# A change to a kernel

A Trainium2 kernel in Tile for eight cores. Each change is traced through the code before it is run; then its result is given, and at the end why.

## The inputs

From the reference program:

~~~python
kernel_name = 'mk_decoder_preln_d1_seqx_r8_921ffb'
~~~

The reference program's inputs, by name, type and shape, before any split over the cores:

~~~text
x: bfloat16 [16, 256, 128]
ctx_1024: bfloat16 [16, 1601, 128]
L0_attn_Wq: bfloat16 [128, 128]
L0_attn_bq: bfloat16 [128]
L0_attn_Wk: bfloat16 [128, 128]
L0_attn_bk: bfloat16 [128]
L0_attn_Wv: bfloat16 [128, 128]
L0_attn_bv: bfloat16 [128]
L0_attn_Wo: bfloat16 [128, 128]
L0_attn_bo: bfloat16 [128]
L0_xattn_prefix_k: bfloat16 [10, 128]
L0_xattn_prefix_v: bfloat16 [10, 128]
L0_ffn_wg: bfloat16 [64, 128]
L0_ffn_shared_w1: bfloat16 [768, 128]
L0_ffn_shared_w2: bfloat16 [128, 384]
L0_ffn_expert_w1: bfloat16 [64, 768, 128]
L0_ffn_expert_w2: bfloat16 [64, 128, 384]
~~~

## The kernel

This version passes the check below.

~~~python
from contextlib import ExitStack
import numpy as np
import ml_dtypes
from concourse import mybir
import concourse.bass as bass
from concourse.kernels.custom_comms.mesh import (
    tile_mesh_allgather_device,
    tile_mesh_alltoall_device,
)
BF = mybir.dt.bfloat16
F16 = mybir.dt.float16
F32 = mybir.dt.float32
I16 = mybir.dt.int16
I32 = mybir.dt.int32
ALU = mybir.AluOpType
ACT = mybir.ActivationFunctionType
AX = mybir.AxisListType
RG = [list(range(8))]
SHARD = ("core_a", "core_b", "hbm")
CAP = 160
def input_shard_spec():
    return {
        "x": (SHARD, None, None),
        "ctx_1024": (SHARD, None, None),
        "L0_ffn_expert_w1": (SHARD, None, None),
        "L0_ffn_expert_w2": (SHARD, None, None),
    }
def _consts():
    P = np.arange(128)
    ident = np.eye(128)
    upper = (P[:, None] <= P[None, :]).astype(np.float32)
    e, t = P // 32, P % 32
    same = e[:, None] == e[None, :]
    strict = (same & (t[:, None] < t[None, :])).astype(np.float32)
    incl = (same & (t[:, None] <= t[None, :])).astype(np.float32)
    causal = np.where(P[None, :] <= P[:, None], 0.0, -1e30)
    ones = np.ones((128, 128))
    tile128 = (t * 128.0 + 256.0)[:, None]
    cb = np.concatenate([ident, causal, ones, upper, strict, incl, tile128, tile128], 1)
    inv = 1.0 / 10000.0 ** (np.arange(0, 128, 2, dtype=np.float32) / 128)
    fr = np.repeat(np.arange(256, dtype=np.float32)[:, None] * inv[None], 2, -1)
    cos, sin = np.cos(fr).T, np.sin(fr).T
    sin = sin * np.where(P % 2 == 0, -1.0, 1.0)[:, None]
    ch = np.concatenate([cos, sin], 1)
    s = np.tile(P[:, None], (1, 5)).astype(np.float32)
    s[:, 4] = 128 + P % 32
    cf = np.concatenate([s, (e * 160.0)[:, None], (e[:, None] == np.arange(4)[None, :]) * 1.0], 1)
    return cb.astype(ml_dtypes.bfloat16), ch.astype(np.float16), cf.astype(np.float32)
def kernel(tc, ins, outs):
    E = mybir.EngineType
    with tc.manual_schedule(engines={E.DVE, E.PE, E.Activation}):
        _kernel(tc, ins, outs)
def _kernel(tc, ins, outs):
    E = mybir.EngineType
    nc = tc.nc
    out = outs[0]
    g = lambda n: ins["L0_" + n]
    x, ctx = ins["x"], ins["ctx_1024"]
    cb_np, ch_np, cf_np = _consts()
    cb_d = nc.inline_tensor(cb_np, name="cb_const")
    ch_d = nc.inline_tensor(ch_np, name="ch_const")
    cf_d = nc.inline_tensor(cf_np, name="cf_const")
    xall = nc.dram_tensor("xall", [4352, 192], F16)
    nc.scalar.preload_act_table_set("natural_log_exp_and_others")
    pid = nc.vector.partition_id()
    es = ExitStack()
    per = es.enter_context(tc.sbuf_pool(name="per", bufs=1))
    pre_cm = tc.sbuf_pool(name="pre", bufs=1)
    pre = pre_cm.__enter__()
    sp, aq, pq = nc.sync.dma_start, nc.scalar.dma_start, nc.gpsimd.dma_start
    V, S, T = nc.vector, nc.scalar, nc.tensor
    eps = per.tile([128, 1], F32, name="eps")
    scr = per.tile([128, 1], F32, name="scr")
    ident16 = per.tile([128, 128], F16, name="ident16")
    xb = per.tile([128, 2, 2, 128], BF, name="xb")
    ch = per.tile([128, 512], F16, name="ch")
    cb = per.tile([128, cb_np.shape[1]], BF, name="cb")
    cf = per.tile([128, cf_np.shape[1]], F32, name="cf")
    wq = per.tile([128, 4, 128], BF, name="wqkvo")
    wsw = per.tile([128, 2, 128], BF, name="wsw")
    bc = per.tile([128, 8], BF, name="bc")
    bcf = per.tile([128, 4], F32, name="bcf")
    bor = per.tile([1, 128], BF, name="bor")
    zrow = per.tile([1, 192], F16, name="zrow")
    va = [pre.tile([128, 13, 129], BF, name=f"va{b}") for b in range(2)]
    kl = [pre.tile([128, 128], BF, name=f"kl{b}") for b in range(2)]
    wgn = pre.tile([64, 128], BF, name="wgn")
    w1n = per.tile([128, 9, 2, 3, 128], BF, name="w1n")
    w2n = per.tile([128, 9, 384], BF, name="w2n")
    V.memset(eps[:], 1e-5)
    for b in range(2):
        V.memset(va[b][:, :, 128:129], 1.0)
    nc.gpsimd.memset(ident16[:], 0.0)
    nc.gpsimd.affine_select(
        out=ident16[:], in_=ident16[:], compare_op=ALU.not_equal, fill=1.0, base=0, pattern=[[-1, 128]], channel_multiplier=1)
    sp(out=xb[:, 0], in_=x[0, :, :].rearrange("(t p) c -> p t c", p=128))
    aq(out=wq[:, 0, :], in_=g("attn_Wq")[:, :])
    aq(out=wq[:, 1, :], in_=g("attn_Wk")[:, :])
    sp(out=xb[:, 1], in_=x[1, :, :].rearrange("(t p) c -> p t c", p=128))
    col = lambda n: g(n)[:].rearrange("(p o) -> p o", o=1)
    for i, n in enumerate(["attn_bq", "attn_bk"]):
        pq(out=bc[:, i : i + 1], in_=col(n))
        src = g(n)[:].rearrange("(p two) -> two p", two=2)
        dst = bc[:, 2 + i : 3 + i].rearrange("(p two) o -> two p o", two=2)
        for j in range(2):
            pq(out=dst[j], in_=src[1 - j].rearrange("(p o) -> p o", o=1))
    sp(out=ch[:], in_=ch_d[:, :])
    aq(out=wq[:, 2, :], in_=g("attn_Wv")[:, :])
    sp(out=cb[:], in_=cb_d[:, :])
    aq(out=wq[:, 3, :], in_=g("attn_Wo")[:, :])
    pq(out=bc[:, 4:5], in_=col("attn_bv"))
    pq(out=bor[:], in_=g("attn_bo")[:].rearrange("(o p) -> o p", o=1))
    for b in range(2):
        sp(out=va[b][0:65, 12, 0:128], in_=ctx[b, 1536:1601, :])
        sp(out=kl[b][0:65, :], in_=ctx[b, 1536:1601, :])
    for b in range(2):
        sp(out=va[b][:, 0:12, 0:128], in_=ctx[b, 0:1536, :].rearrange("(p j) c -> p j c", j=12))
        pq(out=kl[b][65:75, :], in_=g("xattn_prefix_k")[:, :])
        pq(out=va[b][65:75, 12, 0:128], in_=g("xattn_prefix_v")[:, :])
    sp(out=wgn[:], in_=g("ffn_wg")[:, :])
    sp(out=cf[:], in_=cf_d[:, :])
    sp(out=w1n[:, 8], in_=g("ffn_shared_w1")[:, :].rearrange("(a p f) h -> p a f h", a=2, p=128))
    sp(out=w2n[:, 8], in_=g("ffn_shared_w2")[:, :])
    for e in (0, 2, 4, 6, 1, 3, 5, 7):
        sp(out=w1n[:, e], in_=g("ffn_expert_w1")[e, :, :].rearrange("(a p f) h -> p a f h", a=2, p=128))
        if e == 0:
            sp(out=w2n[:, 0:8], in_=g("ffn_expert_w2")[:, :, :].rearrange("e h f -> h e f"))
    cosT, sinT = ch[:, 0:256], ch[:, 256:512]
    ident, causal, ones, upper, strict, incl = (cb[:, i * 128 : i * 128 + 128] for i in range(6))
    tile128 = cb[:, 768:770]
    s_k = lambda k: cf[:, k : k + 1]
    off160 = cf[:, 5:6]
    sel4 = cf[:, 6:10]
    M = per.tile([128, 2, 129], BF, name="M")
    iota_t = per.tile([128, 4096], I16, name="iota_t")
    iota_j = per.tile([128, 640], I16, name="iota_j")
    nc.gpsimd.memset(zrow[:], 0.0)
    pq(out=xall[128:129, :], in_=zrow[:])
    ps1_cm = tc.psum_pool(name="ps1", bufs=1)
    ps = ps1_cm.__enter__()
    NB = dict(S=3, B=2, C=1, T=2)
    def bk(tag, shape, dt=F32, name="bk"):
        return ps.tile(shape, dt, name=name, tag=tag, bufs=NB[tag])
    class Norm:
        def __init__(self, src, dst, name):
            n = len(src)
            self.src, self.dst, self.n = src, dst, n
            self.st = per.tile([128, n, 6], F32, name=name + "st")
            self.mv = per.tile([128, n, 2], F32, name=name + "mv")
            self.rs = per.tile([128, 2, n], F32, name=name + "rs")
        def stats(self, t):
            V.bn_stats(self.st[:, t, :], self.src[t])
            V.bn_aggr(self.mv[:, t, :], self.st[:, t, :])
        def rstd(self):
            S.activation(self.rs[:, 0, :], self.mv[:, :, 1], ACT.Ln, bias=eps[:])
            S.activation(self.rs[:, 1, :], self.rs[:, 0, :], ACT.Exp, scale=-0.5)
        def apply(self, t):
            V.tensor_scalar(
                out=self.dst[t], in0=self.src[t], scalar1=self.mv[:, t, 0:1], scalar2=self.rs[:, 1, t : t + 1],
                op0=ALU.subtract, op1=ALU.mult)
        def front(self):
            for t in range(self.n):
                V.bn_stats(self.st[:, t, :], self.src[t])
            for t in range(self.n):
                V.bn_aggr(self.mv[:, t, :], self.st[:, t, :])
            self.rstd()
        def back(self):
            for t in range(self.n):
                self.apply(t)
    kT = [pre.tile([128, 13 * 128], BF, name=f"kT{b}") for b in range(2)]
    wT = per.tile([128, 81 * 128], BF, name="wT")
    eidx = [8, 0, 2, 4, 6, 1, 3, 5, 7]
    w1T = lambda e, i: wT[:, (eidx.index(e) * 9 + i) * 128 : (eidx.index(e) * 9 + i + 1) * 128]
    w2T = lambda e, f: w1T(e, 6 + f)
    blocks = []
    for b in range(2):
        for j in range(13):
            if j < 12:
                blocks.append((kT[b], j * 128, va[b][:, j, 0:128], 128))
            else:
                blocks.append((kT[b], j * 128, kl[b][0:75, :], 75))
    for n, e in enumerate(eidx):
        for i in range(9):
            src = w1n[:, e, i // 3, i % 3, :] if i < 6 else w2n[:, e, :].rearrange("h (p f) -> h f p", f=3)[:, i - 6, :]
            blocks.append((wT, (n * 9 + i) * 128, src, 128))
    units = []
    for bl in blocks:
        if units and units[-1][0][0] is bl[0] and len(units[-1]) < 8:
            units[-1].append(bl)
        else:
            units.append([bl])
    pend = []
    def flush(eng):
        if pend:
            dst, o, w, tp = pend.pop()
            if eng is S:
                S.copy(dst[:, o : o + w], tp[:, 0:w])
            else:
                V.tensor_copy(dst[:, o : o + w], tp[:, 0:w])
    def fill(engs, alloc=None):
        for c in engs:
            flush(S if c == "S" else V)
            if units:
                u = units.pop(0)
                tp = alloc("XY"[len(units) % 2], [128, 1024], BF, "tp") if alloc else bk("T", [128, 1024], BF, "tp")
                w = 0
                for dst, o, src, kk in u:
                    T.transpose(tp[:, w : w + kk], src, ident[0:kk, 0:kk])
                    w += kk
                pend.append((u[0][0], u[0][1], w, tp))
    B2 = range(2)
    h1 = pre.tile([128, 4, 128], F16, name="h1")
    l1 = [Norm([xb[:, b, t, :] for t in B2], [h1[:, 2 * b + t, :] for t in B2], f"l1{b}") for b in B2]
    for b in B2:
        l1[b].front()
    d, s = (v.rearrange("p i (c two) -> p i c two", two=2) for v in (wsw[:], wq[:, 0:2, :]))
    S.copy(d[:, :, :, 0], s[:, :, :, 1])
    S.copy(d[:, :, :, 1], s[:, :, :, 0])
    for b in B2:
        l1[b].back()
    V.tensor_copy(bcf[:], bc[:, 0:4])
    hT = pre.tile([128, 512], F16, name="hT")
    for b in B2:
        hp = bk("CB"[b], [128, 256], F16, "hp")
        for t in B2:
            T.transpose(hp[:, t * 128 : (t + 1) * 128], h1[:, 2 * b + t, :], ident16[:])
        S.copy(hT[:, b * 256 : b * 256 + 256], hp[:])
    scale = 1.0 / float(np.sqrt(np.float32(128.0)))
    ra = [pre.tile([128, 2, 256], F16, name=f"ra{b}") for b in B2]
    rb = [pre.tile([128, 2, 256], F16, name=f"rb{b}") for b in B2]
    v = pre.tile([128, 4, 128], F16, name="v")
    pqu, pqs = {}, {}
    def rope_pe(b):
        o = slice(b * 256, b * 256 + 256)
        pqu[b], pqs[b] = bk("S", [128, 2, 256], F32, "pqu"), bk("SB"[b], [128, 2, 256], F32, "pqs")
        for dst, w in ((pqs[b], wsw), (pqu[b], wq)):
            for i in B2:
                T.matmul(dst[:, i, :], w[:, i, :], hT[:, o], start=True, stop=True)
        for i in B2:
            S.activation(ra[b][:, i, :], pqu[b][:, i, :], ACT.Identity, bias=bcf[:, i : i + 1])
    def rope_sin(b, i):
        V.scalar_tensor_tensor(
            out=rb[b][:, i, :], in0=pqs[b][:, i, :], scalar=bcf[:, 2 + i : 3 + i], in1=sinT, op0=ALU.add, op1=ALU.mult)
    def rope_cos(b):
        V.tensor_tensor(out=ra[b][:], in0=ra[b][:], in1=cosT.unsqueeze(1).to_broadcast([128, 2, 256]), op=ALU.mult)
    def rope_add(b):
        V.tensor_tensor(out=ra[b][:], in0=ra[b][:], in1=rb[b][:], op=ALU.add)
    def value():
        pv = bk("T", [128, 4, 128], F32, "pv")
        for t in range(4):
            T.matmul(pv[:, t, :], hT[:, t * 128 : (t + 1) * 128], wq[:, 2, :], start=True, stop=True)
        S.copy(v[:], pv[:])
    rope_pe(0)
    rope_pe(1)
    value()
    nc.gpsimd.tensor_copy(M[:, :, 128], tile128)
    nc.gpsimd.iota(iota_j[:, 0:512], pattern=[[160, 4], [1, 128]], base=0, channel_multiplier=0)
    nc.gpsimd.iota(iota_j[:, 512:640], pattern=[[160, 4], [1, 32]], base=128, channel_multiplier=0)
    for c in range(8):
        nc.gpsimd.iota(iota_t[:, c * 512 : c * 512 + 512], pattern=[[1, 512]], base=256 + c * 512, channel_multiplier=0)
    crow = pre.tile([128, 128], F32, name="crow")
    xc = pre.tile([128, 4, 128], F32, name="xc")
    def const_row():
        cps = bk("C", [128, 128], F32, "cps")
        T.matmul(cps[:], bc[:, 4:5].to_broadcast([128, 128]), wq[:, 3, :], start=True, stop=False)
        T.matmul(cps[:], ones[0:1, :], bor[:], start=False, stop=True)
        S.copy(crow[:], cps[:])
        for t in range(4):
            nc.gpsimd.tensor_tensor(out=xc[:, t, :], in0=xb[:, t // 2, t % 2, :], in1=crow[:], op=ALU.add)
    sums = per.tile([128, 2, 4], F32, name="sums")
    nm = per.tile([128, 2, 4], F32, name="nm")
    pr = [pre.tile([128, 384], F16, name=f"pr{b}") for b in B2]
    pT = [pre.tile([128, 384], F16, name=f"pT{b}") for b in B2]
    oT = [pre.tile([128, 256], F16, name=f"oT{b}") for b in B2]
    x1 = [per.tile([128, 2, 128], F32, name=f"x1_{b}") for b in B2]
    sc = {}
    hq = [pre.tile([128, 2, 128], F16, name=f"hq{b}") for b in B2]
    l2 = [Norm([x1[b][:, t, :] for t in B2], [hq[b][:, t, :] for t in B2], f"l2{b}") for b in B2]
    qT = [pre.tile([128, 256], F16, name=f"qT{b}") for b in B2]
    sls = (slice(0, 128), slice(128, 384))
    def scores(b):
        q, k = ra[b][:, 0, :], ra[b][:, 1, :]
        sc[b] = bk("B", [128, 384], F32, f"sc{b}")
        T.matmul(sc[b][:, 0:128], q[:, 0:128], k[:, 0:128], start=True, stop=False)
        T.matmul(sc[b][:, 0:128], ident, causal, start=False, stop=True)
        T.matmul(sc[b][:, 128:384], q[:, 128:256], k[:], start=True, stop=False)
        T.matmul(sc[b][:, 256:384], ident, causal, start=False, stop=True)
    def soft(b):
        for t, sl in enumerate(sls):
            V.tensor_reduce(out=nm[:, 0, 2 * b + t : 2 * b + t + 1], in_=sc[b][:, sl], axis=AX.X, op=ALU.max)
        V.tensor_scalar(
            out=nm[:, 1, 2 * b : 2 * b + 2], in0=nm[:, 0, 2 * b : 2 * b + 2], scalar1=-scale, scalar2=None, op0=ALU.mult)
        for t, sl in enumerate(sls):
            i = 2 * b + t
            S.activation(
                pr[b][:, sl], sc[b][:, sl], ACT.Exp, bias=nm[:, 1, i : i + 1], scale=scale, accum_out=sums[:, 0, i : i + 1])
    def ptrans(b):
        ptp = bk("S", [128, 384], F16, "ptp")
        for j in range(3):
            T.transpose(ptp[:, j * 128 : (j + 1) * 128], pr[b][:, j * 128 : (j + 1) * 128], ident16[:])
        V.tensor_copy(pT[b][:], ptp[:])
    def pvmul(b):
        op = bk("S", [128, 256], F32, "op")
        T.matmul(op[:], v[:, 2 * b, :], pT[b][:, 0:256], start=True, stop=False)
        T.matmul(op[:, 128:256], v[:, 2 * b + 1, :], pT[b][:, 256:384], start=False, stop=True)
        S.copy(oT[b][:], op[:])
        V.reciprocal(sums[:, 1, 2 * b : 2 * b + 2], sums[:, 0, 2 * b : 2 * b + 2])
    def oproj(b):
        pw = bk("S", [128, 2, 128], F32, "pw")
        for t in B2:
            T.matmul(pw[:, t, :], oT[b][:, t * 128 : (t + 1) * 128], wq[:, 3, :], start=True, stop=True)
        for t in B2:
            V.scalar_tensor_tensor(
                out=x1[b][:, t, :], in0=pw[:, t, :], scalar=sums[:, 1, 2 * b + t : 2 * b + t + 1], in1=xc[:, 2 * b + t, :],
                op0=ALU.mult, op1=ALU.add)
        l2[b].front()
    def query(b):
        l2[b].back()
        hp = bk("CB"[b], [128, 256], F16, "hp2")
        for t in B2:
            T.transpose(hp[:, t * 128 : (t + 1) * 128], hq[b][:, t, :], ident16[:])
        S.copy(qT[b][:], hp[:])
    rope_sin(0, 0)
    rope_sin(0, 1)
    rope_cos(0)
    rope_add(0)
    scores(0)
    fill("S")
    rope_sin(1, 0)
    rope_sin(1, 1)
    soft(0)
    rope_cos(1)
    rope_add(1)
    fill("S")
    scores(1)
    const_row()
    ptrans(0)
    soft(1)
    pvmul(0)
    ptrans(1)
    fill("S")
    oproj(0)
    pvmul(1)
    fill("S")
    query(0)
    oproj(1)
    fill("S")
    x2 = [per.tile([128, 2, 128], F32, name=f"x2_{b}") for b in B2]
    x2h = [per.tile([128, 2, 128], F16, name=f"x2h_{b}") for b in B2]
    dg = pre.tile([128, 4, 128], BF, name="dg")
    mx = per.tile([128, 4, 5], F32, name="mx")
    rd = per.tile([128, 4], F32, name="rd")
    xp = [pre.tile([128, 13, 128], F16, name=f"xp{u}") for u in range(4)]
    qu = lambda u: qT[u // 2][:, (u % 2) * 128 : (u % 2 + 1) * 128]
    po = {}
    sqt = {}
    def sq_pe(u, c):
        n = min(512, 1611 - c * 512)
        sqt[u, c] = bk("S", [128, 512], F32, "sq")
        T.matmul(sqt[u, c][:, 0:n], qu(u), kT[u // 2][:, c * 512 : c * 512 + n], start=True, stop=True)
    def sq_max(u, c):
        V.reduce_max(mx[:, u, c : c + 1], sqt[u, c][:, 0 : min(512, 1611 - c * 512)], axis=AX.X)
    def sq_end(u):
        V.tensor_reduce(out=mx[:, u, 4:5], in_=mx[:, u, 0:4], axis=AX.X, op=ALU.max, negate=True)
        V.tensor_scalar(out=dg[:, u, :], in0=ident, scalar1=mx[:, u, 4:5], scalar2=None, op0=ALU.mult)
    def sq(u, c):
        sq_pe(u, c)
        sq_max(u, c)
        if c == 3:
            sq_end(u)
    def sT(u, gi):
        j0 = gi * 4
        n = min(4, 13 - j0)
        kk = 128 if gi < 3 else 75
        s_ = bk("B", [128, 4, 128], F32, "sT")
        for j in range(j0, j0 + n):
            T.matmul(s_[0:kk, j - j0, :], kT[u // 2][:, j * 128 : j * 128 + kk], qu(u), start=True, stop=False)
            T.matmul(s_[0:kk, j - j0, :], ones[:, 0:kk], dg[:, u, :], start=False, stop=True)
        S.activation(xp[u][0:kk, j0 : j0 + n, :], s_[0:kk, 0:n, :], ACT.Exp)
    def pvx(u, gi):
        if gi == 0:
            po[u] = bk("C", [128, 129], F32, "po")
        j0 = gi * 4
        for j in range(j0, min(j0 + 4, 13)):
            kk = 128 if j < 12 else 75
            T.matmul(po[u][:], xp[u][0:kk, j, :], va[u // 2][0:kk, j, :], start=(j == 0), stop=(j == 12))
    def x2u(u):
        b, t = u // 2, u % 2
        V.reciprocal(rd[:, u : u + 1], po[u][:, 128:129])
        V.scalar_tensor_tensor(
            out=x2[b][:, t, :], in0=po[u][:, 0:128], scalar=rd[:, u : u + 1], in1=x1[b][:, t, :], op0=ALU.mult, op1=ALU.add)
    xs = per.tile([128, 4, 192], F16, name="xs")
    hT3 = per.tile([128, 512], F16, name="hT3")
    mk = per.tile([128, 4, 64], BF, name="mk")
    wgT = per.tile([128, 64], BF, name="wgT")
    x2T = per.tile([128, 512], F16, name="x2T")
    m8 = per.tile([128, 4, 8], F32, name="m8")
    nmx = per.tile([128, 4], F32, name="nmx")
    rep = per.tile([128, 4, 64], F32, name="rep")
    ex = per.tile([128, 4, 64], F32, name="ex")
    e8 = per.tile([128, 4, 8], F32, name="e8")
    den = per.tile([128, 2, 4], F32, name="den")
    l3 = [Norm([x2[b][:, t, :] for t in B2], [xs[:, 2 * b + t, 0:128] for t in B2], f"l3{b}") for b in B2]
    lp = {}
    def gate_pe(b):
        hp = bk("S", [128, 256], F16, "hp3")
        for t in B2:
            T.transpose(hp[:, t * 128 : (t + 1) * 128], xs[:, 2 * b + t, 0:128], ident16[:])
        S.copy(hT3[:, b * 256 : b * 256 + 256], hp[:])
    def gate_lp(b):
        lp[b] = bk("S", [128, 2, 64], F32, "lp")
        for t in B2:
            o = b * 256 + t * 128
            T.matmul(lp[b][:, t, :], hT3[:, o : o + 128], wgT[:], start=True, stop=True)
    def top8(b):
        r = slice(2 * b, 2 * b + 2)
        for t in B2:
            V.max(m8[:, 2 * b + t, :], lp[b][:, t, :])
        for t in B2:
            V.match_replace(rep[:, 2 * b + t, :], m8[:, 2 * b + t, :], lp[b][:, t, :], -3.0e38)
        V.tensor_tensor(out=mk[:, r, :], in0=rep[:, r, :], in1=lp[b][:], op=ALU.is_lt)
        V.tensor_scalar(out=nmx[:, r], in0=m8[:, r, 0], scalar1=-1.0, scalar2=None, op0=ALU.mult)
    def gexp(b):
        for t in B2:
            i = 2 * b + t
            S.activation(e8[:, i, :], m8[:, i, :], ACT.Exp, bias=nmx[:, i : i + 1], accum_out=den[:, 0, i : i + 1])
            S.activation(ex[:, i, :], lp[b][:, t, :], ACT.Exp, bias=nmx[:, i : i + 1])
    def gw(b):
        r = slice(2 * b, 2 * b + 2)
        V.tensor_scalar(out=den[:, 0, r], in0=den[:, 0, r], scalar1=1.1920929e-07, scalar2=None, op0=ALU.max)
        V.reciprocal(den[:, 1, r], den[:, 0, r])
        V.tensor_tensor(out=ex[:, r, :], in0=ex[:, r, :], in1=mk[:, r, :], op=ALU.mult)
        V.tensor_tensor(
            out=xs[:, r, 128:192], in0=ex[:, r, :], in1=den[:, 1, r].unsqueeze(2).to_broadcast([128, 2, 64]), op=ALU.mult)
    xv = xall[256:4352, :].rearrange("(r b t p) c -> b r t p c", r=8, b=2, t=2)
    def publish(b):
        tile_mesh_allgather_device(
            tc, xv[b], xs[:, 2 * b : 2 * b + 2, :], "R p t c -> S R t p c", replica_groups=RG, stream=f"h{b}")
    for c in range(4):
        sq_pe(0, c)
        sq_max(0, c)
        if c == 1:
            query(1)
    sq_end(0)
    for c in range(4):
        sq(1, c)
    fill("S")
    for gi in range(4):
        sT(0, gi)
        sq(2, gi)
    fill("S")
    for gi in range(4):
        sT(1, gi)
        if gi < 2:
            pvx(0, 2 * gi)
            pvx(0, 2 * gi + 1)
        if gi == 1:
            x2u(0)
        sq(3, gi)
    fill("S")
    tpg = bk("T", [128, 64], BF, "tpg")
    T.transpose(tpg[:], wgn[:], ident[0:64, 0:64])
    for gi in range(4):
        sT(2, gi)
        if gi < 2:
            pvx(1, 2 * gi)
            pvx(1, 2 * gi + 1)
        if gi == 1:
            x2u(1)
            l3[0].stats(0)
            l3[0].stats(1)
    l3[0].rstd()
    sT(3, 0)
    S.copy(wgT[:], tpg[:])
    l3[0].back()
    sT(3, 1)
    for gi in range(2):
        pvx(2, gi)
    gate_pe(0)
    sT(3, 2)
    for gi in range(2, 4):
        pvx(2, gi)
    sT(3, 3)
    gate_lp(0)
    x2u(2)
    l3[1].stats(0)
    top8(0)
    for gi in range(4):
        pvx(3, gi)
    gexp(0)
    fill("S")
    x2u(3)
    l3[1].stats(1)
    l3[1].rstd()
    gw(0)
    publish(0)
    l3[1].back()
    fill("S")
    gate_pe(1)
    gate_lp(1)
    fill("S")
    top8(1)
    snd = per.tile([128, 2, 128], BF, name="snd")
    cp = bk("S", [128, 2, 128], F32, "cp")
    for gg in B2:
        lm = mk[:].rearrange("p t (e g) -> p (t e) g", g=2)[:, :, gg]
        T.matmul(cp[:, gg, :], lm, upper, start=True, stop=True)
    V.tensor_copy(snd[:], cp[:])
    with tc.collective(replica_groups=RG, shared_outs=[M[:]], sems=1, stream="m") as cc:
        (recv,) = cc.sems
        inc = 0
        for gg in B2:
            inc += cc.remote_dma_broadcast_einops(
                M[:, gg, 0:128], snd[:, gg, :], remote_sem=recv, rearrange="R (t S e) f -> S (e R t) f", sizes=dict(t=4, e=4))
        cc.wait_inc(recv, inc, acquire=[M[:]])
    gexp(1)
    gw(1)
    publish(1)
    nc.scalar.activation(scr[:], eps[:], ACT.Silu)
    for b in B2:
        nc.gpsimd.tensor_copy(x2h[b][:], x2[b][:])
    fill("SS")
    flush(S)
    ps1_cm.__exit__(None, None, None)
    pre_cm.__exit__(None, None, None)
    ps2 = es.enter_context(tc.psum_pool(name="ps2", bufs=1, reuse_waits="tile"))
    moe = es.enter_context(tc.sbuf_pool(name="moe", bufs=1, reuse_waits="tile"))
    NB2 = dict(Q=4, U=2, X=1, Y=1)
    def b2(tag, shape, dt=F32, name="b2"):
        return ps2.tile(shape, dt, name=name, tag=tag, bufs=NB2[tag])
    gs = moe.tile([128, 3, 512], BF, name="gs")
    rng = moe.tile([128, 2, 2], F32, name="rng")
    H = [moe.tile([128, 2, 640], BF, name=f"H{gg}") for gg in B2]
    idf = moe.tile([128, 10], F32, name="idf")
    idi = moe.tile([128, 10], I32, name="idi")
    wsl = moe.tile([128, 10], F32, name="wsl")
    ST = moe.tile([128, 12, 2, 1024], BF, name="ST")
    xg = moe.tile([128, 10, 192], F16, name="xg")
    XT = [moe.tile([128, 4, 160], F16, name=f"XT{gg}") for gg in B2]
    GT = [moe.tile([128, 3, 4, 160], BF, name=f"GT{gg}") for gg in B2]
    Yw = moe.tile([128, 10, 128], BF, name="Yw")
    sup = {}
    def shared_up(f):
        a, c = b2("U", [128, 512], name="sa"), b2("U", [128, 512], name="sc2")
        T.matmul(c[:], w1T(8, 3 + f), hT3[:], start=True, stop=True)
        T.matmul(a[:], w1T(8, f), hT3[:], start=True, stop=True)
        sl = moe.tile([128, 512], BF, name="sl", bufs=2)
        S.activation(sl[:], c[:], ACT.Silu)
        sup[f] = a, sl
    def shared_mul(f):
        V.tensor_tensor(out=gs[:, f, :], in0=sup[f][0][:], in1=sup[f][1][:], op=ALU.mult)
    bp = b2("Y", [128, 2, 2], name="bp")
    T.matmul(bp[:, 0, :], strict, M[:, :, 127], start=True, stop=True)
    T.matmul(bp[:, 1, :], incl, M[:, :, 127], start=True, stop=True)
    V.tensor_scalar(out=rng[:], in0=bp[:], scalar1=float(CAP), scalar2=off160, op0=ALU.min, op1=ALU.add)
    G = {}
    def masks(gg):
        V.tensor_scalar(out=H[gg][:, 0, :], in0=iota_j[:], scalar1=rng[:, 0, gg : gg + 1], scalar2=None, op0=ALU.is_ge)
        V.tensor_scalar(
            out=H[gg][:, 1, :], in0=iota_j[:], scalar1=rng[:, 1, gg : gg + 1], scalar2=-1.0, op0=ALU.is_ge, op1=ALU.mult)
        V.tensor_scalar(
            out=M[:, gg, 0:128], in0=M[:, gg, 0:128], scalar1=bp[:, 0, gg : gg + 1], scalar2=255.0, op0=ALU.add, op1=ALU.min)
    def gmul(n):
        gg, k = done[n]
        G[n] = b2("Q", [128, 129], name="G")
        for h in B2:
            T.matmul(G[n][:], H[gg][:, h, k * 128 : (k + 1) * 128], M[:, gg, :], start=(h == 0), stop=(h == 1))
    def slots(n):
        gg, k = done[n]
        kk = gg * 5 + k
        jk = moe.tile([128, 128], BF, name="jk", bufs=2)
        V.tensor_scalar(
            out=jk[:], in0=G[n][:, 0:128], scalar1=s_k(k), scalar2=G[n][:, 128:129], op0=ALU.is_le, op1=ALU.add,
            accum_out=idf[:, kk : kk + 1])
        V.tensor_copy(idi[:, kk : kk + 1], idf[:, kk : kk + 1])
        nc.gpsimd.indirect_dma_start(
            xg[:, kk, :], None, xall[:, :], bass.IndirectOffsetOnAxis(ap=idi[:, kk : kk + 1], axis=0))
    stv = iota_t[:].rearrange("p (h c i f) -> p h i c f", h=2, c=4, i=2)
    stx = lambda kk, hi: kk if not hi else 10 + kk // 5
    def onehot(kk, i, hi=0, at=None):
        V.tensor_scalar(
            out=ST[:, stx(kk, hi) if at is None else at, i, :].rearrange("p (c f) -> p c f", c=4), in0=stv[:, hi, i],
            scalar1=idf[:, kk : kk + 1], scalar2=None, op0=ALU.is_equal)
    def weight(n):
        gg, k = done[n]
        kk = gg * 5 + k
        if k < 4:
            V.tensor_copy(wsl[:, kk : kk + 1], xg[:, kk, bass.ds(pid * 8 + (128 + 2 * k + gg), 1)])
        else:
            jw = moe.tile([128, 4], F32, name="jw", bufs=2)
            wv = moe.tile([128, 8], F32, name="wv", bufs=2)
            V.tensor_copy(wv[:], xg[:, kk, bass.ds(pid * 8 + 128, 8)])
            V.scalar_tensor_tensor(
                out=jw[:], in0=wv[:].rearrange("p (k g) -> p k g", g=2)[:, :, gg], scalar=1.0, in1=sel4, op0=ALU.mult, op1=ALU.mult,
                accum_out=wsl[:, kk : kk + 1])
    def xpose(n):
        gg, k = done[n]
        kk = gg * 5 + k
        xq = b2("X", [128, 128], F16, "xq")
        T.transpose(xq[:], xg[:, kk, 0:128], ident16[:])
        if k < 4:
            S.copy(XT[gg][:, k, 0:128], xq[:])
        else:
            S.copy(XT[gg][:, :, 128:160], xq[:].rearrange("p (e s) -> p e s", e=4))
    def up(n):
        gg, k = done[n]
        e = k * 2 + gg
        c, a = b2("U", [128, 3, 160], name="ec"), b2("U", [128, 3, 160], name="ea")
        for f in range(3):
            T.matmul(c[:, f, :], w1T(e, 3 + f), XT[gg][:, k, :], start=True, stop=True)
        for f in range(3):
            T.matmul(a[:, f, :], w1T(e, f), XT[gg][:, k, :], start=True, stop=True)
        sl = moe.tile([128, 3, 160], BF, name="sle", bufs=2)
        S.activation(sl[:], c[:], ACT.Silu)
        V.tensor_tensor(out=GT[gg][:, :, k, :], in0=a[:], in1=sl[:], op=ALU.mult)
    def down(n):
        gg, k = done[n]
        kk = gg * 5 + k
        y = b2("Y", [128, 128], name="y")
        if k < 4:
            for f in range(3):
                T.matmul(y[:], GT[gg][:, f, k, 0:128], w2T(k * 2 + gg, f), start=(f == 0), stop=(f == 2))
        else:
            for kq in range(4):
                for f in range(3):
                    T.matmul(
                        y[32 * kq : 32 * kq + 32, :], GT[gg][:, f, kq, 128:160], w2T(kq * 2 + gg, f),
                        start=(f == 0), stop=(f == 2), tile_position=(0, 32 * kq))
        S.activation(Yw[:, kk, :], y[:], ACT.Copy, scale=wsl[:, kk : kk + 1])
    done = [(0, 4), (0, 0), (0, 1), (0, 2), (0, 3), (1, 4), (1, 0), (1, 1), (1, 2), (1, 3)]
    KK = [gg * 5 + k for gg, k in done]
    accs = {}
    def comb(i, hi, n, start, stop, tag="Q", at=None):
        for h in B2:
            qi = (i, hi, h)
            if start:
                accs[qi] = b2(tag[h % len(tag)], [128, 512], name="acc")
            T.matmul(
                accs[qi][:], Yw[:, KK[n], :], ST[:, stx(KK[n], hi) if at is None else at, i, h * 512 : h * 512 + 512],
                start=start, stop=stop)
    so = [moe.tile([128, 8, 256], BF, name=f"so{i}") for i in B2]
    def evac(i, hi, h, eng):
        dst = so[i][:, 4 * hi + 2 * h : 4 * hi + 2 * h + 2, :].rearrange("p c f -> p (c f)")
        if eng is S:
            S.copy(dst, accs[i, hi, h][:])
        else:
            V.tensor_copy(dst, accs[i, hi, h][:])
    masks(0)
    for n in range(4):
        gmul(n)
    slots(0)
    gmul(4)
    slots(1)
    shared_up(0)
    fill("S", b2)
    slots(2)
    masks(1)
    gmul(5)
    gmul(6)
    slots(3)
    gmul(7)
    slots(4)
    shared_mul(0)
    gmul(8)
    slots(5)
    gmul(9)
    fill("S", b2)
    shared_up(1)
    fill("S", b2)
    slots(6)
    shared_mul(1)
    slots(7)
    slots(8)
    shared_up(2)
    while units or pend:
        fill("S", b2)
    slots(9)
    shared_mul(2)
    for b in B2:
        xt = b2("XY"[b], [128, 256], F16, "xt")
        for t in B2:
            T.transpose(xt[:, t * 128 : (t + 1) * 128], x2h[b][:, t, :], ident16[:])
        S.copy(x2T[:, b * 256 : b * 256 + 256], xt[:])
    fl = moe.tile([128, 2, 4], BF, name="fl")
    fi = moe.tile([1, 9], I32, name="fi")
    V.tensor_scalar(
        out=fl[:], in0=idf[:].rearrange("p (g k) -> p g k", k=5)[:, :, 0:4], scalar1=2303.5, scalar2=None, op0=ALU.is_gt)
    def flags():
        fp_ = b2("Y", [1, 8], name="flp")
        T.matmul(fp_[:], ones[:, 0:1], fl[:].rearrange("p g k -> p (g k)"), start=True, stop=True)
        V.tensor_copy(fi[:, 0:8], fp_[:])
        with nc.allow_low_precision("counts up to 1024"):
            V.tensor_reduce(out=fi[:, 8:9], in_=fp_[:], axis=AX.X, op=ALU.add)
        return nc.values_load(
            fi[0:1, 8:9], engines=[E.PE, E.DVE], min_val=0, max_val=1024, skip_runtime_bounds_check_because="a count")
    order = [1, 2, 3, 4, 0, 6, 7, 8, 9, 5]
    ready, low = [], [[], []]
    def step_down(n):
        weight(n)
        down(n)
        ready.append(n)
    def step_comb(i, n):
        comb(i, 0, n, not low[i], len(low[i]) == 9)
        low[i].append(n)
    def hot(n):
        for i in B2:
            onehot(KK[n], i)
    xpose(0)
    xpose(1)
    hot(1)
    up(1)
    xpose(2)
    flag = flags()
    up(2)
    hot(2)
    xpose(3)
    step_down(1)
    for n in (3, 4, 6, 7, 8, 9):
        up(n)
        hot(n)
        if n == 4:
            xpose(5)
        if n < 9:
            xpose(6 if n == 4 else n + 1)
        old = list(ready)
        ready.clear()
        for m in old:
            step_comb(0, m)
            step_comb(1, m)
        if n == 6:
            step_down(4)
            hot(0)
            step_down(0)
        else:
            step_down(n - 1)
    hot(5)
    for i in B2:
        for n in (0, 5):
            onehot(KK[n], i, 1)
    old = list(ready)
    for m in old:
        step_comb(0, m)
    step_down(9)
    step_down(5)
    for m in old:
        step_comb(1, m)
    comb(0, 1, 0, True, False, "U")
    step_comb(0, 9)
    step_comb(0, 5)
    comb(0, 1, 5, False, True, "U")
    def rare(i):
        with tc.If(flag > 0):
            for n in range(1, 10):
                if n != 5:
                    onehot(KK[n], i, 1, KK[n])
                    comb(i, 1, n, False, True, at=KK[n])
    def finish(i):
        rare(i)
        for hi in B2:
            evac(i, hi, 0, S)
            evac(i, hi, 1, V)
        ri = moe.tile([128, 8, 256], BF, name=f"ri{i}")
        tile_mesh_alltoall_device(tc, ri[:], so[i][:], replica_groups=RG, stream=f"a{i}")
        return ri
    def total(i, ri):
        fo = moe.tile([128, 2, 128], BF, name=f"fo{i}")
        fp = [b2("U", [128, 128], name="fp") for t in B2]
        for t in B2:
            tok = bass.ds(i * 256 + t, 128, step=2)
            for f in range(3):
                T.matmul(fp[t][:], gs[:, f, tok], w2T(8, f), start=(f == 0), stop=False)
            T.matmul(fp[t][:], x2T[:, tok], ident16[:], start=False, stop=False)
        for t in B2:
            for r in range(8):
                T.matmul(fp[t][:], ri[:, r, bass.ds(t, 128, step=2)], ident, start=False, stop=(r == 7))
        S.copy(fo[:, 0, :], fp[0][:])
        V.tensor_copy(fo[:, 1, :], fp[1][:])
        og = moe.tile([128, 8, 256], BF, name=f"og{i}")
        tile_mesh_allgather_device(
            tc, og[:], fo[:].rearrange("p t c -> p (t c)"), "R p f -> S p R f", replica_groups=RG, stream=f"o{i}")
        nc.sync.dma_start(out=out[:, :, :].rearrange("(r b) (p t) c -> b p r (t c)", b=2, t=2)[i], in_=og[:])
    ri0 = finish(0)
    step_comb(1, 9)
    step_comb(1, 5)
    for m in (0, 5):
        comb(1, 1, m, m == 0, m == 5, "XY")
    ri1 = finish(1)
    total(0, ri0)
    total(1, ri1)
    es.close()
~~~

## The check

Each version is built for the chip and then run in the instruction-level simulator with its race detector on. The run must end, and the outputs must be finite and agree with the reference within bounds. A version can fail by a data race, a semaphore race, a deadlock, NaN or inf, wrong values, a read of memory that it has not written, or a refusal by the build. The simulator fills memory that was never written with NaN and refuses most reads of bytes that still belong to an earlier tile. Tile gives a tile its slot at its first write; tiles of one tag take their slots in the order in which the code first writes them, while other ready work may be reordered; a deadlock over slots is found when the kernel is built.

## Change 1, to the kernel above

~~~diff
--- before.py
+++ after.py
@@ -519,7 +519,7 @@
     nc.scalar.activation(scr[:], eps[:], ACT.Silu)
     for b in B2:
         nc.gpsimd.tensor_copy(x2h[b][:], x2[b][:])
-    fill("SS")
+    fill("S")
     flush(S)
     ps1_cm.__exit__(None, None, None)
     pre_cm.__exit__(None, None, None)
@@ -539,16 +539,14 @@
     XT = [moe.tile([128, 4, 160], F16, name=f"XT{gg}") for gg in B2]
     GT = [moe.tile([128, 3, 4, 160], BF, name=f"GT{gg}") for gg in B2]
     Yw = moe.tile([128, 10, 128], BF, name="Yw")
-    sup = {}
+    sa = moe.tile([128, 3, 512], BF, name="sa")
+    sl3 = moe.tile([128, 3, 512], BF, name="sl3")
     def shared_up(f):
-        a, c = b2("U", [128, 512], name="sa"), b2("U", [128, 512], name="sc2")
+        a, c = b2("U", [128, 512], name="pa"), b2("U", [128, 512], name="pc")
         T.matmul(c[:], w1T(8, 3 + f), hT3[:], start=True, stop=True)
         T.matmul(a[:], w1T(8, f), hT3[:], start=True, stop=True)
-        sl = moe.tile([128, 512], BF, name="sl", bufs=2)
-        S.activation(sl[:], c[:], ACT.Silu)
-        sup[f] = a, sl
-    def shared_mul(f):
-        V.tensor_tensor(out=gs[:, f, :], in0=sup[f][0][:], in1=sup[f][1][:], op=ALU.mult)
+        S.activation(sl3[:, f, :], c[:], ACT.Silu)
+        S.copy(sa[:, f, :], a[:])
     bp = b2("Y", [128, 2, 2], name="bp")
     T.matmul(bp[:, 0, :], strict, M[:, :, 127], start=True, stop=True)
     T.matmul(bp[:, 1, :], incl, M[:, :, 127], start=True, stop=True)
@@ -577,8 +575,8 @@
             xg[:, kk, :], None, xall[:, :], bass.IndirectOffsetOnAxis(ap=idi[:, kk : kk + 1], axis=0))
     stv = iota_t[:].rearrange("p (h c i f) -> p h i c f", h=2, c=4, i=2)
     stx = lambda kk, hi: kk if not hi else 10 + kk // 5
-    def onehot(kk, i, hi=0, at=None):
-        V.tensor_scalar(
+    def onehot(kk, i, hi=0, at=None, eng=V):
+        eng.tensor_scalar(
             out=ST[:, stx(kk, hi) if at is None else at, i, :].rearrange("p (c f) -> p c f", c=4), in0=stv[:, hi, i],
             scalar1=idf[:, kk : kk + 1], scalar2=None, op0=ALU.is_equal)
     def weight(n):
@@ -612,6 +610,7 @@
             T.matmul(a[:, f, :], w1T(e, f), XT[gg][:, k, :], start=True, stop=True)
         sl = moe.tile([128, 3, 160], BF, name="sle", bufs=2)
         S.activation(sl[:], c[:], ACT.Silu)
+        weight(n)
         V.tensor_tensor(out=GT[gg][:, :, k, :], in0=a[:], in1=sl[:], op=ALU.mult)
     def down(n):
         gg, k = done[n]
@@ -645,13 +644,14 @@
             S.copy(dst, accs[i, hi, h][:])
         else:
             V.tensor_copy(dst, accs[i, hi, h][:])
+    shared_up(0)
     masks(0)
     for n in range(4):
         gmul(n)
     slots(0)
     gmul(4)
     slots(1)
-    shared_up(0)
+    shared_up(1)
     fill("S", b2)
     slots(2)
     masks(1)
@@ -660,27 +660,24 @@
     slots(3)
     gmul(7)
     slots(4)
-    shared_mul(0)
     gmul(8)
     slots(5)
     gmul(9)
-    fill("S", b2)
-    shared_up(1)
+    shared_up(2)
     fill("S", b2)
     slots(6)
-    shared_mul(1)
     slots(7)
     slots(8)
-    shared_up(2)
+    slots(9)
+    for f in range(3):
+        nc.gpsimd.tensor_tensor(out=gs[:, f, :], in0=sa[:, f, :], in1=sl3[:, f, :], op=ALU.mult)
+    for b in B2:
+        xt = b2("XY"[b], [128, 256], F16, "xt")
+        for t in B2:
+            T.transpose(xt[:, t * 128 : (t + 1) * 128], x2h[b][:, t, :], ident16[:])
+        S.copy(x2T[:, b * 256 : b * 256 + 256], xt[:])
     while units or pend:
         fill("S", b2)
-    slots(9)
-    shared_mul(2)
-    for b in B2:
-        xt = b2("XY"[b], [128, 256], F16, "xt")
-        for t in B2:
-            T.transpose(xt[:, t * 128 : (t + 1) * 128], x2h[b][:, t, :], ident16[:])
-        S.copy(x2T[:, b * 256 : b * 256 + 256], xt[:])
     fl = moe.tile([128, 2, 4], BF, name="fl")
     fi = moe.tile([1, 9], I32, name="fi")
     V.tensor_scalar(
@@ -691,12 +688,12 @@
         V.tensor_copy(fi[:, 0:8], fp_[:])
         with nc.allow_low_precision("counts up to 1024"):
             V.tensor_reduce(out=fi[:, 8:9], in_=fp_[:], axis=AX.X, op=ALU.add)
+    def flag_load():
         return nc.values_load(
             fi[0:1, 8:9], engines=[E.PE, E.DVE], min_val=0, max_val=1024, skip_runtime_bounds_check_because="a count")
     order = [1, 2, 3, 4, 0, 6, 7, 8, 9, 5]
     ready, low = [], [[], []]
     def step_down(n):
-        weight(n)
         down(n)
         ready.append(n)
     def step_comb(i, n):
@@ -710,7 +707,9 @@
     hot(1)
     up(1)
     xpose(2)
-    flag = flags()
+    for n in (0, 5):
+        for i in B2:
+            onehot(KK[n], i, 1, eng=nc.gpsimd)
     up(2)
     hot(2)
     xpose(3)
@@ -720,6 +719,7 @@
         hot(n)
         if n == 4:
             xpose(5)
+            flags()
         if n < 9:
             xpose(6 if n == 4 else n + 1)
         old = list(ready)
@@ -729,25 +729,27 @@
             step_comb(1, m)
         if n == 6:
             step_down(4)
+            weight(0)
             hot(0)
             step_down(0)
         else:
             step_down(n - 1)
+    weight(5)
     hot(5)
-    for i in B2:
-        for n in (0, 5):
-            onehot(KK[n], i, 1)
-    old = list(ready)
-    for m in old:
+    for m in ready:
         step_comb(0, m)
+        step_comb(1, m)
+    flag = flag_load()
     step_down(9)
     step_down(5)
-    for m in old:
-        step_comb(1, m)
-    comb(0, 1, 0, True, False, "U")
-    step_comb(0, 9)
-    step_comb(0, 5)
-    comb(0, 1, 5, False, True, "U")
+    for i in B2:
+        comb(i, 1, 0, True, False, ("UU", "XY")[i])
+    for i in B2:
+        step_comb(i, 9)
+        step_comb(i, 5)
+        for h in B2:
+            evac(i, 0, h, (S, V)[h])
+        comb(i, 1, 5, False, True)
     def rare(i):
         with tc.If(flag > 0):
             for n in range(1, 10):
@@ -756,9 +758,8 @@
                     comb(i, 1, n, False, True, at=KK[n])
     def finish(i):
         rare(i)
-        for hi in B2:
-            evac(i, hi, 0, S)
-            evac(i, hi, 1, V)
+        evac(i, 1, 0, S)
+        evac(i, 1, 1, V)
         ri = moe.tile([128, 8, 256], BF, name=f"ri{i}")
         tile_mesh_alltoall_device(tc, ri[:], so[i][:], replica_groups=RG, stream=f"a{i}")
         return ri
@@ -780,10 +781,6 @@
             tc, og[:], fo[:].rearrange("p t c -> p (t c)"), "R p f -> S p R f", replica_groups=RG, stream=f"o{i}")
         nc.sync.dma_start(out=out[:, :, :].rearrange("(r b) (p t) c -> b p r (t c)", b=2, t=2)[i], in_=og[:])
     ri0 = finish(0)
-    step_comb(1, 9)
-    step_comb(1, 5)
-    for m in (0, 5):
-        comb(1, 1, m, m == 0, m == 5, "XY")
     ri1 = finish(1)
     total(0, ri0)
     total(1, ri1)
~~~

### Trace

**Step 1. The diff in order.**
- h1: `fill("SS")` becomes `fill("S")` just before `ps1_cm.__exit__`; one fewer unit leaves `units` in the first phase.
- h2: `sup`, `sl` and `shared_mul` go; `sa` and `sl3`, [128,3,512] BF each, come in. ACT now evacuates both U-tag banks.
- h3: `onehot` gains `eng`.
- h4: `weight(n)` moves into `up`.
- h5: `shared_up` calls move earlier; the three `fill("S", b2)` ahead of the `while` become two; `slots(9)` and the `xt` block (tags X and Y) move ahead of the `while`; Pool writes `gs`.
- h6: `flags` is split; `flag_load` is new.
- h7: high one-hots for n = 0, 5 go to Pool; `flags()` runs at n == 4; `weight(0)` and `weight(5)` become explicit.
- h8: the tail combs are reordered, tags `("UU", "XY")[i]`; low evacuations come earlier; `finish` evacuates only hi = 1.

**Step 2. h1: how many units are left?** `blocks` holds 13 for kT[0], 13 for kT[1] and 9*9 = 81 for wT. A unit takes at most 8 blocks of one destination, so kT gives 2 + 2 and wT gives 11, 15 in all. The `fill("S")` calls under ps1 come after `scores(0)`, `rope_add(1)`, `ptrans(1)`, `pvmul(1)`, `oproj(1)`, the `sq(1, c)` loop, the `sT(0, gi)` loop, the `sT(1, gi)` loop, `gexp(0)`, `l3[1].back()` and `gate_lp(1)`: eleven. The last one now adds one instead of two, so 12 are popped (13 before). Three remain: numbers 12, 13 and 14, wT blocks 64-71, 72-79 and 80. `flush(S)` empties `pend` before the pool exit, so no ps1 tile is left open.

Do the leftovers read memory of the closed `pre` pool? Their sources are `w1n` and `w2n`, both `per.tile`. Closed.

**Step 3. h2: new tiles and U.** Each `shared_up(f)` allocates two U tiles (bufs 2), and both are read on ACT by `S.activation(sl3[:, f, :], c[:]...)` and `S.copy(sa[:, f, :], a[:])`. For f = 1 the matmul into `a` waits for those reads at f = 0, which stand earlier on ACT. `w1T(8, ...)` are wT blocks 0-5, transposed in unit 4 and flushed long before. Growth is 2 * 3072 bytes, less two `sl` buffers of 1024, about 4 KiB; the total cannot be formed cheaply, and `pre` has been freed.

**Step 4. h5: Q slots.** gmul 0-3 take the four Q banks. gmul(4) needs G[0], read by `slots(0)`, which is earlier on DVE. gmul(5) and gmul(6) need `slots(1)` and `slots(2)`; gmul(7), (8) and (9) follow slots 3, 4 and 5. `masks(1)` precedes gmul(5). Nothing circular here.

**Step 5. h5: X and Y slots, by hand.** `NB2 = dict(Q=4, U=2, X=1, Y=1)`, so X and Y have one slot each. `fill` first flushes `pend`, then does `u = units.pop(0)` and picks `"XY"[len(units) % 2]`.

- `bp` takes Y first; its last reader is `masks(1)` on DVE.
- Fill after `shared_up(1)`: `pend` is empty. Unit 12 is popped, len = 2, tag X. `pend` = unit 12.
- Fill after `shared_up(2)`: unit 12 is flushed by `S.copy`, so X becomes free. Unit 13 is popped, len = 1, tag Y. `pend` = unit 13, in Y, with its copy to wT not yet issued.
- `slots(7)`, `slots(8)`, `slots(9)` and the Pool products do not touch `pend`.
- xt for b = 0: tag X, free once the unit 12 copy is done. Its ACT copy follows.
- xt for b = 1: tag Y, still held by unit 13.
- Only then comes `while units or pend: fill("S", b2)`, whose first call flushes unit 13.

Can xt(1) get its slot? The slot is taken at the first write, the `T.transpose` on PE. That needs the release of unit 13's tile, which depends on its reader `S.copy(dst[:, o : o + w], tp[:, 0:w])` in `flush`. The ACT order is: copy xt(0), copy xt(1) to `x2T[:, 256:512]`, then the copy of unit 13.

**Step 6. Can ACT reorder?** `tc.manual_schedule(engines={E.DVE, E.PE, E.Activation})` is entered around the whole kernel, so ACT and PE keep the written order; the Trainium skill too calls ScalarE's queue strict FIFO. The copy of xt(1) waits for the PE transposes into xt(1); those wait for Y; Y waits for the unit 13 copy; that copy stands behind the copy of xt(1) on ACT. The cycle closes on every schedule and does not depend on data.

Did the old order have it? There, two units were left, the third `fill("S", b2)` flushed the last one, and the `xt` block followed the `while`, with X and Y both drained. The count of 15 is what matters: with 12 popped, the parity puts the pending unit in Y. Had it been in X, xt(0) would have met the same cycle, so a slip in parity does not rescue this.

**Step 7. h3 and h7, Pool one-hots.** `onehot(..., eng=nc.gpsimd)` reads `iota_t` and `idf` in SBUF and writes ST rows 10 and 11; no PSUM is involved. The `gs` product likewise reads `sa` and `sl3` in SBUF. `idf` columns for n = 0 and 5 were written by `slots`. Legal by memory.

**Step 8. h4 and h7, weights.** `up` runs for n = 1, 2, 3, 4, 6, 7, 8, 9, and each now calls `weight(n)` before `step_down(n)`. n = 0 and 5 have explicit calls before their `step_down`. Every `wsl` column is written before `S.activation(Yw...)` reads it.

**Step 9. h6 and h8.** `flags()` fills `fi` in the n == 4 trip; `flag_load()` follows later, before `rare`. Its `flp` tile takes Y between `y` tiles whose reads precede it. For i = 0 the high combs take both U banks after `up(9)`. For i = 1 they take X and Y after the last `xq` and after `down(5)`, which are read earlier on ACT. Low banks are evacuated after `step_comb(i, 5)`, with all ten terms in, and `rare` touches only hi = 1. No further fault shows.

**Step 10. Weighing.** One fault was found: the moved `xt` block asks for the only Y slot while unit 13 still holds it, and the releasing copy is behind xt(1)'s own copy on ACT. It is certain on every schedule and, as a cycle over slots, should be met while the kernel is built, before any value is computed. The forecast is a deadlock.

Verdict before the run: it deadlocks (chance of passing: 3 in 100).

### Result

The version deadlocked.

~~~text
concourse.bass_interp.DeadlockException: Deadlock detected!
Tile xt_1024 (needed by I-1025, InstMatmult from kernel.py::677) is waiting for a slot of tag 'Y' of pool 'ps2' (bufs=1); all of that tag's slots are held by tp_984.
If the tiles on a line above must be live at the same time, raise bufs= for their tag or give some of them another tag.
Core 0, ins I-1026, InstMatmult from kernel.py::677 deadlocked waiting for instruction I-1025, InstMatmult from kernel.py::677 to start in instruction I-1026
Core 0, ins I-1027, InstTensorCopy from kernel.py::678 deadlocked waiting for instruction I-1026, InstMatmult from kernel.py::677 to complete in instruction I-1027
Core 0, ins I-1027, InstTensorCopy from kernel.py::678 deadlocked waiting for instruction I-1025, InstMatmult from kernel.py::677 to complete in instruction I-1027
Core 0, ins I-1028, InstTensorCopy from kernel.py::197 deadlocked waiting for instruction I-1027, InstTensorCopy from kernel.py::678 to start in instruction I-1028
Core 0, ins I-1030, InstMatmult from kernel.py::208 deadlocked waiting for instruction I-1026, InstMatmult from kernel.py::677 to start in instruction I-1030
Core 0, ins I-1031, InstTensorCopy from kernel.py::197 deadlocked waiting for instruction I-1030, InstMatmult from kernel.py::208 to complete in instruction I-1031
Core 0, ins I-1031, InstTensorCopy from kernel.py::197 deadlocked waiting for instruction I-1028, InstTensorCopy from kernel.py::197 to start in instruction I-1031
Core 0, ins I-1036, InstMatmult from kernel.py::598 deadlocked waiting for instruction I-1030, InstMatmult from kernel.py::208 to start in instruction I-1036
Core 0, ins I-1037, InstTensorCopy from kernel.py::602 deadlocked waiting for instruction I-1036, InstMatmult from kernel.py::598 to complete in instruction I-1037
Core 0, ins I-1037, InstTensorCopy from kernel.py::602 deadlocked waiting for instruction I-
~~~

## Trying a fix

Step 5 found it: the message's `xt_1024` is xt(1), and `tp_984`, holding the only `Y`, is unit 13. I-1028 at line 197 is its release copy, behind I-1027. A repair must flush unit 13 before the `xt` block, which can then stay ahead of the `while`.

~~~diff
--- before.py
+++ after.py
@@ -672,4 +672,5 @@
     for f in range(3):
         nc.gpsimd.tensor_tensor(out=gs[:, f, :], in0=sa[:, f, :], in1=sl3[:, f, :], op=ALU.mult)
+    flush(S)
     for b in B2:
         xt = b2("XY"[b], [128, 256], F16, "xt")
~~~

The added `flush(S)` puts unit 13's copy before both `xt` copies on ACT, so Y is free for xt(1). The `while` then starts with `pend` empty, puts unit 14 in X behind xt(0)'s copy, and flushes it on its second call. No tile is added. What remains is what the deadlock hid: Pool one-hots, BF rounding of `sa`, and the tail's U, X and Y slots, which close when recounted. Chance of passing: 84 in 100.

The patched version passed the check.

The run confirms that `flush(S)` cures the deadlock, and no second fault shows; the patched version was not run on a chip. It keeps the whole change, `xt` ahead of the `while` included; only unit 13's copy can no longer come after the `xt` copies. One word goes too far: "must flush unit 13 before the `xt` block". By the ACT order of step 5, any point ahead of xt(1)'s copy is enough; only the place in the patch was run.

## Why change 1 failed

The rule comes from the code and the message. With one slot and the written order kept by `manual_schedule`, the reader that frees a tile must stand, on its engine, ahead of any instruction that waits for the next tile of its tag.

In the kernel before the change, the third `fill("S", b2)` flushed the last unit and the `xt` block followed the `while`, so both tags were drained.

On a chip. The build stops while the instructions are being ordered, so no program exists and nothing reaches a chip.

The trace in hindsight. No step needs its verdict changed. Step 5 decided it, with step 6 closing the cycle on ACT. Step 6's remark that a pending tile in X would have met the same cycle also holds, since xt(0) takes X and its copy too would stand ahead of the flush.

The patched version keeps the Pool one-hots, moved weights, split flag and reordered tail of steps 7 to 9, and passes with them together; none was tested alone. Step 3 left the space total unsummed; the patched version builds with the same tiles. The trace named no second fault.

To carry over. When a block that allocates from a single-slot tag is moved ahead of the loop that drains a deferred copy, count which tile is still pending and in which tag. Under a manual schedule, the copy that frees the slot must be written ahead of any instruction on its engine that waits, directly or through another engine, for the next tile of that tag; writing it before that tile is the safe order.
